# A change to a kernel

A Trainium2 kernel in Tile for eight cores. Each change is traced through the code before it is run; then its result is given, and at the end why.

## The inputs

From the reference program:

~~~python
kernel_name = 'mk_early_fusion_d1_tok_img1024_r4_6f1664'
~~~

The reference program's inputs, by name, type and shape, before any split over the cores:

~~~text
x: bfloat16 [16, 512, 256, 4]
txt: bfloat16 [16, 128, 256]
L0_tok_weight: bfloat16 [256, 4]
L0_tok_weighted_sum: bfloat16 [256, 256]
L0_attn_Wq: bfloat16 [256, 256]
L0_attn_bq: bfloat16 [256]
L0_attn_Wk: bfloat16 [256, 256]
L0_attn_bk: bfloat16 [256]
L0_attn_Wv: bfloat16 [256, 256]
L0_attn_bv: bfloat16 [256]
L0_attn_Wo: bfloat16 [256, 256]
L0_attn_bo: bfloat16 [256]
L0_ffn_sim_matrix: bfloat16 [256, 16]
L0_ffn_gates: bfloat16 [16]
L0_ffn_q_proj: bfloat16 [16, 256, 128]
L0_ffn_k_proj: bfloat16 [16, 256, 128]
L0_ffn_v_proj: bfloat16 [16, 256, 128]
L0_ffn_o_proj: bfloat16 [16, 128, 256]
~~~

## The kernel

This version passes the check below.

~~~python
import numpy as np
from concourse import bass, mybir
from concourse.libnrt import PhysicalAddress, get_dma_mask_from_physical, logical_to_physical_core_id
from concourse.masks import make_identity
ACT = mybir.ActivationFunctionType
OP = mybir.AluOpType
AX = mybir.AxisListType
F32 = mybir.dt.float32
BF = mybir.dt.bfloat16
CORES = ("core_a", "core_b", "hbm")
NB = 2
NT = 5
P = 128
def input_shard_spec():
    return {"x": (CORES, None, None, None), "txt": (CORES, None, None)}
def kernel(tc, ins, outs):
    nc = tc.nc
    out = outs[0]
    x, txt = ins["x"], ins["txt"]
    recv = nc.dram_tensor("recv", [8 * NB, NT * P, 256], BF)
    wdr = nc.dram_tensor("wdr", [NB * NT, 16 * P], BF)
    with tc.sbuf_pool(name="const", bufs=1) as cp, tc.sbuf_pool(name="work", bufs=2) as wp, \
            tc.psum_pool(name="ps", bufs=2) as pp:
        def two_k(name):
            return wp.tile([P, 1024], BF, name=name, tag="pT", bufs=16)
        def four_k(name):
            return wp.tile([P, 2048], BF, name=name, tag="wb", bufs=7)
        def bank2():
            return pp.tile([P, 2, 512], F32, tag="s", name="s")
        def acc():
            return pp.tile([P, 512], F32, tag="acc", name="acc", bufs=1)
        def mbank():
            return pp.tile([P, 512], F32, tag="m", name="m", bufs=2)
        def tbank(shape, dt=BF):
            return pp.tile(shape, dt, tag="t", name="t", bufs=1)
        xs = {(b, t): two_k(f"x{b}{t}") for b in range(NB) for t in range(4)}
        txts = cp.tile([P, NB, 256], BF, name="txts")
        stage = four_k("stage")
        ws_n = stage[:, 0:512].rearrange("p (h i) -> p h i", h=2)
        wbc = stage[:, 512:1536]
        wnat = four_k("wnat")
        wn = {n: wnat[:, 512 * i:512 * i + 512].rearrange("p (h i) -> p h i", h=2) for i, n in enumerate("qkvo")}
        def load_x(b, t):
            nc.sync.dma_start(out=xs[b, t][:], in_=x[b, t * P:(t + 1) * P, :, :].rearrange("p i d -> p (i d)"))
        def load_w(n):
            nc.scalar.dma_start(out=wn[n], in_=ins[f"L0_attn_W{n}"][:, :].rearrange("(h p) i -> p h i", p=P))
        ident = cp.tile([P, P], BF, name="ident")
        make_identity(nc, ident[:])
        nc.sync.dma_start(out=ws_n, in_=ins["L0_tok_weighted_sum"][:, :].rearrange("(h p) i -> p h i", p=P))
        nc.scalar.dma_start(out=wbc, in_=ins["L0_tok_weight"][:, :].rearrange("o d -> (o d)").partition_broadcast(P))
        load_x(0, 0)
        load_w("o")
        load_x(0, 1)
        bv = cp.tile([P, 2], BF, name="bv")
        nc.scalar.dma_start(out=bv[:], in_=ins["L0_attn_bv"][:].rearrange("(h p) -> p h", p=P))
        bo = cp.tile([P, 256], BF, name="bo")
        nc.scalar.dma_start(out=bo[:], in_=ins["L0_attn_bo"][:].partition_broadcast(P))
        load_x(0, 2)
        nc.scalar.dma_start(out=txts[:], in_=txt[:, :, :].rearrange("b p c -> p b c"))
        load_x(0, 3)
        for n in "qkv":
            load_w(n)
        brow = wp.tile([P, 8, P], BF, name="brow", tag="xw", bufs=5)[0:1, :, :].rearrange("p a c -> p (a c)").rearrange("p (n h d) -> p n h d", n=2, d=32)
        nc.vector.memset(brow[:, 0, :, :], 0.0)
        nc.vector.memset(brow[:, 1, :, :], 1.0)
        for n in range(2):
            nc.sync.dma_start(out=brow[:, n, :, 0:16], in_=ins["L0_attn_b" + "qk"[n]][:].rearrange("(o h d) -> o h d", o=1, d=16))
        for t in range(4):
            load_x(1, t)
        sim = cp.tile([P, 2, 16], BF, name="sim")
        nc.sync.dma_start(out=sim[:], in_=ins["L0_ffn_sim_matrix"][:, :].rearrange("(p h) e -> p h e", p=P))
        gt = cp.tile([P, 16], BF, name="gt")
        nc.sync.dma_start(out=gt[:], in_=ins["L0_ffn_gates"][:].partition_broadcast(P))
        wq, wk, wv = (cp.tile([P, 16, 2, 128], BF, name=f"moe_{n}") for n in "qkv")
        wo = cp.tile([P, 16, 256], BF, name="moe_o")
        for n, w in (("q", wq), ("k", wk), ("v", wv)):
            nc.sync.dma_start(out=w[:], in_=ins[f"L0_ffn_{n}_proj"][:, :, :].rearrange("e (p h) c -> p e h c", p=P))
        nc.sync.dma_start(out=wo[:], in_=ins["L0_ffn_o_proj"][:, :, :].rearrange("e h c -> h e c"))
        onesf = cp.tile([P, P], F32, name="onesf")
        nc.vector.memset(onesf[:], 1.0)
        mj = cp.tile([P, 4], F32, name="mj")
        nc.vector.memset(mj[:], 0.0)
        for j in range(4):
            nc.vector.memset(mj[32 * j:32 * j + 32, j:j + 1], 1.0)
        mhalf = cp.tile([P, 16], F32, name="mhalf")
        nc.gpsimd.memset(mhalf[:], -0.5)
        io16 = cp.tile([P, 16], F32, name="io16")
        nc.gpsimd.iota(io16[:], pattern=[[1, 16]], base=0, channel_multiplier=0, allow_small_or_imprecise_dtypes=True)
        def transposed(src, dst_view, eng):
            ps = tbank([P, 2, 2, P])
            for ch in range(2):
                for oh in range(2):
                    nc.tensor.transpose(ps[:, ch, oh, :], src[:, oh, ch * P:(ch + 1) * P], ident[:])
            eng(dst_view, ps)
        wc = four_k("wc")[:].rearrange("p (a d o) -> p a d o", a=2, d=4)
        wsT = cp.tile([P, 2, 256], BF, name="wsT")
        transposed(ws_n, wsT, lambda d, ps: nc.vector.tensor_copy(d[:], ps[:].rearrange("p a b c -> p a (b c)")))
        wbv = wbc.rearrange("p (o d) -> p d o", d=4)
        for ih in range(2):
            for d in range(4):
                nc.vector.tensor_mul(wc[:, ih, d, :], wsT[:, ih, :], wbv[:, d, :])
        wqkT = []
        for n in "qk":
            w = cp.tile([P, 2, 16, 32], BF, name=f"w{n}T")
            nc.gpsimd.memset(w[:], 0.0)
            ps = tbank([P, 2, 2, P])
            for ch in range(2):
                for oh in range(2):
                    nc.tensor.transpose(ps[:, ch, oh, :], wn[n][:, oh, ch * P:(ch + 1) * P], ident[:])
            for ch in range(2):
                nc.scalar.copy(w[:, ch, :, 0:16], ps[:, ch, :, :].rearrange("p a (h d) -> p (a h) d", d=16))
            wqkT.append(w)
        wvT = cp.tile([P, 2, 256], BF, name="wvT")
        woT = cp.tile([P, 2, 256], BF, name="woT")
        transposed(wn["v"], wvT, lambda d, ps: nc.scalar.copy(d[:], ps[:].rearrange("p a b c -> p a (b c)")))
        transposed(wn["o"], woT, lambda d, ps: nc.scalar.copy(d[:], ps[:].rearrange("p a b c -> p a (b c)")))
        bqkf = cp.tile([P, 2, 4], F32, name="bqkf")
        ps = tbank([P, 8], F32)
        for n in range(2):
            for g in range(4):
                nc.tensor.matmul(ps[:, 4 * n + g:4 * n + g + 1], lhsT=brow[0:1, n, 4 * g:4 * g + 4, :].rearrange("p a c -> p (a c)"),
                                 rhs=brow[0:1, 1, 0, 31:32], start=True, stop=True)
        nc.vector.tensor_copy(bqkf[:].rearrange("p a b -> p (a b)"), ps[:])
        b2 = cp.tile([P, 256], F32, name="b2")
        ps = acc()
        for ch in range(2):
            nc.tensor.matmul(ps[:, 0:256], lhsT=bv[:, ch:ch + 1].to_broadcast([P, P]), rhs=woT[:, ch, :], start=ch == 0, stop=ch == 1)
        nc.vector.tensor_add(b2[:], ps[:, 0:256], bo[:])
        simf = cp.tile([P, 2, 16], F32, name="simf")
        sn = cp.tile([P, 2, 16], BF, name="sn")
        snn = cp.tile([P, 16], F32, name="snn")
        sig = cp.tile([P, 16], F32, name="sig")
        nc.vector.tensor_mul(simf[:], sim[:], sim[:])
        ps = tbank([P, 16], F32)
        for ch in range(2):
            nc.tensor.matmul(ps[:], lhsT=onesf[:], rhs=simf[:, ch, :], start=ch == 0, stop=ch == 1)
        nc.vector.tensor_copy(snn[:], ps[:])
        nc.vector.tensor_scalar(snn[:], snn[:], 1e-24, None, op0=OP.max)
        nc.gpsimd.tensor_tensor(snn[:], snn[:], mhalf[:], op=OP.pow)
        nc.vector.tensor_mul(sn[:], sim[:], snn[:].unsqueeze(1).to_broadcast([P, 2, 16]))
        nc.scalar.activation(sig[:], gt[:], ACT.Tanh, scale=0.5)
        nc.vector.tensor_scalar(sig[:], sig[:], 0.5, 0.5, op0=OP.mult, op1=OP.add)
        hb = cp.tile([P, NB, NT, 256], F32, name="hb")
        xn1T = cp.tile([P, NB, 2, NT * P], BF, name="xn1T")
        qkT = cp.tile([P, NB, 2, 4, NT * P], BF, name="qkT")
        qT, kT = (qkT[:, :, n, :, :] for n in range(2))
        v = cp.tile([P, NB, NT, 16, 17], BF, name="v")
        nc.gpsimd.memset(v[:], 1.0)
        neg = cp.tile([P, P], F32, name="neg")
        nc.gpsimd.memset(neg[:], 0.0)
        nc.gpsimd.affine_select(out=neg[:], in_=neg[:], compare_op=OP.is_ge, fill=-1e30, base=0, pattern=[[-1, P]], channel_multiplier=1)
        ab = cp.tile([P, 2, NB, 4], F32, name="ab")
        fq = cp.tile([P, NB, NT * P], BF, name="fq")
        fk = cp.tile([P, NB, NT * P], BF, name="fk")
        fv = cp.tile([P, NB, NT, P], BF, name="fv")
        outs_sb = cp.tile([P, NB, NT, 256], BF, name="outs_sb")
        def norm_tile(src, dst, norm=False):
            st = wp.tile([P, 6], F32, name="st", bufs=4)
            mv = wp.tile([P, 2], F32, name="mv", bufs=4)
            va = wp.tile([P, 2], F32, name="va", bufs=4)
            rs = wp.tile([P, 2], F32, name="rs", bufs=4)
            nc.vector.bn_stats(st[:], src)
            nc.vector.bn_aggr(mv[:], st[:])
            n = 1 + norm
            nc.vector.tensor_scalar(va[:, 0:1], mv[:, 1:2], 1e-5, None, op0=OP.add)
            if norm:
                nc.vector.tensor_scalar(va[:, 1:2], mv[:, 1:2], 256.0, 1e-36, op0=OP.mult, op1=OP.max)
            nc.gpsimd.tensor_tensor(rs[:, 0:n], va[:, 0:n], mhalf[:, 0:n], op=OP.pow)
            nc.vector.tensor_scalar(dst, src, mv[:, 0:1], rs[:, 0:1], op0=OP.subtract, op1=OP.mult)
            if norm:
                rn = wp.tile([P, 1], F32, name="rn", bufs=4)
                nc.vector.tensor_scalar(rn[:], rs[:, 1:2], va[:, 0:1], rs[:, 0:1], op0=OP.mult, op1=OP.mult)
                nc.vector.tensor_scalar(rn[:], rn[:], 1e12, None, op0=OP.min)
                return rn
        now = [0.0]
        done = {}
        free = {"s": [0.0, 0.0], "acc": [0.0], "t": [0.0], "m": [0.0, 0.0], "pT": [0.0] * 8, "wb": [0.0] * 4}
        act = [0.0]
        dve = [0.0]
        def mm(out_, lhsT, rhs, start, stop):
            n = 1
            for d in rhs.shape[1:]:
                n *= d
            nc.tensor.matmul(out_, lhsT=lhsT, rhs=rhs, start=start, stop=stop)
            now[0] += max(n, 64) / 1950.0 + 0.003
        def tp(out_, in_):
            nc.tensor.transpose(out_, in_, ident[:])
            now[0] += P / 1950.0 + 0.003
        def take(tag):
            free[tag].sort()
            return free[tag].pop(0)
        def give(tag, after=0.0, n=1):
            free[tag] += [now[0] + after] * n
        def on_act(cost):
            act[0] = max(act[0], now[0] + 0.25) + cost
            return act[0] - now[0]
        def on_dve(cost, start=0.2):
            dve[0] = max(dve[0], now[0] + start) + cost
            return dve[0] - now[0] + 0.1
        def ready_at(w):
            t = 0.0
            for item in w:
                if isinstance(item, float):
                    t = max(t, item)
                elif isinstance(item, tuple):
                    if item not in done:
                        return None
                    t = max(t, done[item])
                else:
                    if not free[item]:
                        return None
                    t = max(t, min(free[item]))
            return t
        def run(procs):
            procs = [[g, ()] for g in procs]
            while procs:
                best, first = None, None
                for p in procs:
                    t = ready_at(p[1])
                    if t is None:
                        continue
                    if t <= now[0]:
                        best = p
                        break
                    if first is None or t < first:
                        first = t
                if best is None:
                    assert first is not None, [p[1] for p in procs]
                    now[0] = first
                    continue
                try:
                    best[1] = tuple(next(best[0]))
                except StopIteration:
                    procs.remove(best)
        def after(us):
            return now[0] + us
        def tok(b, t):
            if t < 4:
                tag = "t" if b else "s"
                yield [tag]
                take(tag)
                pt = tbank([P, 8, P])[:] if b else pp.tile([P, 2048], BF, tag="s", name="sx")[:, 0:1024].rearrange("p (a c) -> p a c", a=8)
                xv = xs[b, t][:].rearrange("p (h i d) -> p h d i", h=2, d=4)
                for ih in range(2):
                    for d in range(4):
                        tp(pt[:, ih * 4 + d, :], xv[:, ih, d, :])
                xT = wp.tile([P, 8, P], BF, name="xT", tag="xw", bufs=5)
                nc.scalar.copy(xT[:, 0:4, :], pt[:, 0:4, :])
                nc.vector.tensor_copy(xT[:, 4:8, :], pt[:, 4:8, :])
                lat = max(on_act(0.5), on_dve(0.35))
                give(tag, lat)
                give("pT")
                yield ["m", after(lat)]
                take("m")
                ph = mbank()
                for k in range(8):
                    mm(ph[:, 0:256], xT[:, k, :], wc[:, k // 4, k % 4, :], k == 0, k == 7)
                h = ph[:, 0:256]
            else:
                h = txts[:, b, :]
            xn = wp.tile([P, 256], BF, name="xn1", bufs=4)
            norm_tile(h, xn[:])
            on_dve(0.5)
            dve[0] += 0.5
            lat = on_dve(0.5) + 0.4
            nc.vector.tensor_add(hb[:, b, t, :], h, b2[:])
            if t < 4:
                give("m", on_dve(0.35))
            yield ["t", after(lat)]
            take("t")
            pt = tbank([P, 2, P])
            for ch in range(2):
                tp(pt[:, ch, :], xn[:, ch * P:(ch + 1) * P])
            nc.scalar.copy(xn1T[:, b, :, t * P:(t + 1) * P], pt[:])
            lat = on_act(0.3)
            give("t", lat)
            done["tok", b, t] = after(lat)
            if b == 1 and all(("tok", b, i) in done for i in range(NT)):
                give("wb")
        def qkv(b):
            yield [("tok", b, t) for t in range(NT)]
            for n in range(2):
                for g in range(4):
                    yield ["s"]
                    take("s")
                    ps = bank2()
                    pf = ps[:].rearrange("p a c -> p (a c)")
                    for lo, hi in ((0, 512), (512, 640)):
                        for ch in range(2):
                            mm(pf[:, lo:hi], wqkT[n][:, ch, 4 * g:4 * g + 4, :].rearrange("p a c -> p (a c)"), xn1T[:, b, ch, lo:hi], ch == 0, ch == 1)
                    dst = (qT, kT)[n][:, b, g, :]
                    nc.scalar.activation(dst, pf[:, 0:640], ACT.Identity, bias=bqkf[:, n, g:g + 1])
                    nc.vector.tensor_reduce(ab[:, n, b, g:g + 1], dst, axis=AX.X, op=OP.max, apply_absolute_value=True)
                    lat = on_act(0.7)
                    give("s", lat)
                    on_dve(0.75, lat)
            for t in range(NT):
                yield ["m"]
                take("m")
                ps = mbank()
                for ch in range(2):
                    mm(ps[:, 0:256], xn1T[:, b, ch, t * P:(t + 1) * P], wvT[:, ch, :], ch == 0, ch == 1)
                nc.vector.tensor_copy(v[:, b, t, :, 0:16], ps[:, 0:256].rearrange("p (h d) -> p h d", d=16))
                give("m", on_dve(0.35))
            nc.vector.tensor_mul(ab[:, 0, b, :], ab[:, 0, b, :], ab[:, 1, b, :])
            hd = wp.tile([P, 4, 4], F32, name="hd")
            nc.vector.tensor_mul(hd[:], ab[:, 0, b, :].unsqueeze(2).to_broadcast([P, 4, 4]), mj[:].unsqueeze(1).to_broadcast([P, 4, 4]))
            yield [after(on_dve(0.2)), "acc"]
            take("acc")
            ps = acc()
            mm(ps[:, 0:16], onesf[:], hd[:].rearrange("p a b -> p (a b)"), True, True)
            bd = wp.tile([P, 1], F32, name="bd")
            nc.vector.tensor_reduce(bd[:], ps[:, 0:16], axis=AX.X, op=OP.max)
            fl = wp.tile([P, 1], mybir.dt.int32, name="fl")
            nc.vector.tensor_scalar(fl[:], bd[:], 300.0, None, op0=OP.is_le)
            lat = on_dve(0.2)
            give("acc", lat)
            yield [after(lat + 0.3)]
            fix(b, fl)
            done["q", b] = after(0.3)
        def fix(b, fl):
            safe = nc.values_load(fl[0:1, 0:1], engines=[mybir.EngineType.PE, mybir.EngineType.DVE], min_val=0, max_val=1)
            with tc.If(safe < 1):
                for qt in range(NT):
                    nk = (qt + 1) * P
                    mx = wp.tile([P, 4, 4, 32], BF, name="mx", bufs=1)
                    nc.vector.memset(mx[:], 0.0)
                    for h in range(16):
                        g, j = h // 4, h % 4
                        qh = wp.tile([P, P], BF, name="qh")
                        nc.vector.tensor_scalar(qh[:], qT[:, b, g, qt * P:nk], mj[:, j:j + 1], None, op0=OP.mult)
                        ps = bank2()
                        pf = ps[:].rearrange("p a c -> p (a c)")
                        for lo, hi in ((0, min(nk, 512)), (512, nk)):
                            if lo < hi:
                                nc.tensor.matmul(pf[:, lo:hi], lhsT=qh[:], rhs=kT[:, b, g, lo:hi], start=True, stop=True)
                        nc.vector.tensor_add(pf[:, nk - P:nk], pf[:, nk - P:nk], neg[:])
                        nc.vector.tensor_reduce(mx[:, g, j, 16:17], pf[:, 0:nk], axis=AX.X, op=OP.max, negate=True)
                    pt = tbank([P, 4, P])
                    for g in range(4):
                        nc.tensor.transpose(pt[:, g, :], mx[:, g, :, :].rearrange("p a c -> p (a c)"), ident[:])
                    nc.vector.tensor_add(qT[:, b, :, qt * P:nk], qT[:, b, :, qt * P:nk], pt[:])
        pT = {}
        def scores(b):
            yield [("q", b)]
            for qt in range(NT):
                qz = wp.tile([P, 4, 4, P], BF, name="qz", bufs=3)
                for j in range(4):
                    eng = nc.gpsimd if j > 1 and qt else nc.vector
                    eng.tensor_scalar(qz[:, :, j, :], qT[:, b, :, qt * P:(qt + 1) * P], mj[:, j:j + 1], None, op0=OP.mult)
                lat = on_dve(0.4 if qt else 0.8)
                if qt == 0:
                    yield [after(lat)]
                for kt in reversed(range(qt + 1)):
                    for gp in range(2):
                        yield ["s", "pT"]
                        take("s")
                        take("pT")
                        ps = bank2()
                        for gg in range(2):
                            g = 2 * gp + gg
                            mm(ps[:, gg, :], kT[:, b, g, kt * P:(kt + 1) * P], qz[:, g, :, :].rearrange("p j q -> p (j q)"), True, True)
                        dst = two_k("pT")[:]
                        pT[b, qt, gp, kt] = dst.rearrange("p (g j q) -> p g j q", g=2, j=4)
                        nc.scalar.activation(dst, ps[:].rearrange("p a c -> p (a c)"), ACT.Exp, scale=0.25)
                        if kt == qt:
                            nc.gpsimd.affine_select(out=dst, in_=dst, compare_op=OP.is_ge, fill=0.0, base=0,
                                                    pattern=[[0, 8], [1, P]], channel_multiplier=-1)
                        give("s", on_act(0.91) + 0.1)
                done["exp", b, qt] = act[0] + (1.3 if qt == 0 else 0.2)
        wb = {}
        xT2 = {}
        def chain(b, t):
            yield [("exp", b, t), "acc"]
            take("acc")
            po = acc()
            pv = po[:, 0:272].rearrange("p (h d) -> p h d", d=17)
            for h in range(16):
                for kt in range(t + 1):
                    mm(pv[:, h, :], pT[b, t, h // 8, kt][:, h // 4 % 2, h % 4, :], v[:, b, kt, h, :], kt == 0, kt == t)
                if h % 8 == 7:
                    give("pT", 0.1, t + 1)
                if h % 4 == 3 and h < 15:
                    yield []
            rc = wp.tile([P, 16, 1], F32, name="rc")
            nc.vector.reciprocal(rc[:], pv[:, :, 16:17])
            at = wp.tile([P, 256], BF, name="at")
            nc.vector.tensor_mul(at[:].rearrange("p (h d) -> p h d", d=16), pv[:, :, 0:16], rc[:].to_broadcast([P, 16, 16]))
            lat = on_dve(0.5)
            give("acc", lat)
            yield [after(lat), "t"]
            take("t")
            pt = tbank([P, 2, P])
            for ch in range(2):
                tp(pt[:, ch, :], at[:, ch * P:(ch + 1) * P])
            aT = wp.tile([P, 2, P], BF, name="aT")
            nc.vector.tensor_copy(aT[:], pt[:])
            lat = on_dve(0.2)
            give("t", lat)
            yield [after(lat), "acc"]
            take("acc")
            ph = acc()
            for ch in range(2):
                mm(ph[:, 0:256], aT[:, ch, :], woT[:, ch, :], ch == 0, ch == 1)
            nc.vector.tensor_add(hb[:, b, t, :], ph[:, 0:256], hb[:, b, t, :])
            give("acc", on_dve(0.35))
            xn = wp.tile([P, 256], BF, name="xn2")
            n2 = norm_tile(hb[:, b, t, :], xn[:], norm=True)
            on_dve(0.6)
            yield [after(on_dve(0.6, 2.0)), "t"]
            take("t")
            pt = tbank([P, 2, P])
            xv = xn[:].rearrange("p (c h) -> p h c", h=2)
            for ch in range(2):
                tp(pt[:, ch, :], xv[:, ch, :])
            xT = xT2[b, t] = wp.tile([P, 2, P], BF, name="xn2T", bufs=10)
            nc.vector.tensor_copy(xT[:], pt[:])
            lat = on_dve(0.2)
            give("t", lat)
            yield [after(lat), "acc"]
            take("acc")
            pl = acc()
            for ch in range(2):
                mm(pl[:, 0:16], xT[:, ch, :], sn[:, ch, :], ch == 0, ch == 1)
            lg = wp.tile([P, 16], F32, name="lg")
            nc.vector.scalar_tensor_tensor(lg[:], in0=pl[:, 0:16], scalar=n2[:], in1=sig[:], op0=OP.mult, op1=OP.subtract)
            give("acc", on_dve(0.15))
            m8 = wp.tile([P, 8], F32, name="m8")
            i8 = wp.tile([P, 8], mybir.dt.uint32, name="i8")
            nc.vector.max_with_indices(m8[:], i8[:], lg[:])
            ie = wp.tile([P, 2], F32, name="ie")
            nc.vector.tensor_copy(ie[:], i8[:, 0:2])
            fb = wp.tile([P, 16], F32, name="fb")
            f2 = wp.tile([P, 16], F32, name="f2")
            nc.vector.tensor_scalar(f2[:], io16[:], ie[:, 1:2], None, op0=OP.is_equal)
            nc.vector.scalar_tensor_tensor(fb[:], in0=io16[:], scalar=ie[:, 0:1], in1=f2[:], op0=OP.is_equal, op1=OP.add)
            ia = wp.tile([P, 1], F32, name="ia")
            nc.vector.tensor_scalar(ia[:], m8[:, 0:1], 0.0, None, op0=OP.is_le)
            mk = wp.tile([P, 16], F32, name="mk")
            nc.vector.tensor_scalar(mk[:], lg[:], 0.0, None, op0=OP.is_gt)
            nc.vector.scalar_tensor_tensor(mk[:], in0=fb[:], scalar=ia[:], in1=mk[:], op0=OP.mult, op1=OP.add)
            gm = wp.tile([P, 1], F32, name="gm")
            nc.vector.tensor_scalar(gm[:], m8[:, 0:1], 0.0, -1.0, op0=OP.max, op1=OP.mult)
            nc.vector.tensor_scalar(lg[:], lg[:], 0.0, None, op0=OP.max)
            nc.scalar.activation(lg[:], lg[:], ACT.Exp, bias=gm[:])
            ws = wp.tile([P, 1], F32, name="ws")
            we = wp.tile([P, 16], F32, name="we")
            nc.vector.scalar_tensor_tensor(we[:], in0=lg[:], scalar=1.0, in1=mk[:], op0=OP.mult, op1=OP.mult, accum_out=ws[:])
            nc.vector.reciprocal(ws[:], ws[:])
            wbf = wp.tile([P, 16], BF, name="wbf")
            nc.vector.tensor_scalar(wbf[:], we[:], ws[:], None, op0=OP.mult)
            on_dve(1.0)
            yield [after(on_dve(0.3, 2.8) + 0.3), "t", "wb"]
            take("t")
            take("wb")
            pw = tbank([16, P])
            tp(pw[:], wbf[:])
            wt = wp.tile([16, P], BF, name="wt")
            nc.vector.tensor_copy(wt[:], pw[:])
            give("t", on_dve(0.15))
            i = b * NT + t
            nc.sync.dma_start(out=wdr[i, :].rearrange("(e t) -> e t", e=16), in_=wt[:])
            w = wb[b, t] = four_k("wb")[:].rearrange("p (e t) -> p e t", e=16)
            nc.sync.dma_start(out=w.rearrange("p e t -> p (e t)"), in_=wdr[i, :].partition_broadcast(P))
            done["w", b, t] = after(8.5)
        def moe(b):
            for t in range(NT):
                yield [("w", b, t)]
                w = wb[b, t]
                xT = xT2[b, t]
                xw = []
                for i in range(4):
                    xw.append(wp.tile([P, 4, 2, P], BF, name="xw", bufs=5))
                    nc.vector.tensor_mul(xw[i][:], xT[:].unsqueeze(1).to_broadcast([P, 4, 2, P]), w[:, 4 * i:4 * i + 4, :].unsqueeze(2).to_broadcast([P, 4, 2, P]))
                yield [after(on_dve(2.4))]
                for n, wt in enumerate((wq, wk, wv)):
                    yield ["m"]
                    take("m")
                    ps = mbank()
                    for i in range(32):
                        if i % 8 == 0 and i:
                            yield []
                        a, m = wt[:, i // 2, i % 2, :], xw[i // 8][:, i // 2 % 4, i % 2, :]
                        if n == 2:
                            a, m = m, a
                        mm(ps[:, 0:P], a, m, i == 0, i == 31)
                    dst = fv[:, b, t, :] if n == 2 else (fq, fk)[n][:, b, t * P:(t + 1) * P]
                    nc.scalar.copy(dst, ps[:, 0:P])
                    give("m", 0.6)
            done["moe", b] = after(0.6)
        sc = float(1.0 / np.sqrt(128.0))
        def ffn(b, t):
            yield [("moe", b), "s"]
            take("s")
            ps = bank2()
            pf = ps[:].rearrange("p a c -> p (a c)")
            for lo, hi in ((0, 512), (512, 640)):
                mm(pf[:, lo:hi], fq[:, b, t * P:(t + 1) * P], fk[:, b, lo:hi], True, True)
            m = wp.tile([P, 1], F32, name="fm")
            nc.vector.tensor_reduce(m[:], pf[:, 0:640], axis=AX.X, op=OP.max)
            nc.vector.tensor_scalar(m[:], m[:], -sc, None, op0=OP.mult)
            pr = wp.tile([P, 640], BF, name="pr")
            rsum = wp.tile([P, 1], F32, name="rsum", bufs=4)
            nc.scalar.activation(pr[:], pf[:, 0:640], ACT.Exp, scale=sc, bias=m[:], accum_out=rsum[:])
            nc.vector.reciprocal(rsum[:], rsum[:])
            lat = on_dve(0.8) + 0.9
            give("s", lat)
            yield [after(lat + 0.1), "t"]
            take("t")
            pt = tbank([P, NT, P])
            for kt in range(NT):
                tp(pt[:, kt, :], pr[:, kt * P:(kt + 1) * P])
            fpT = wp.tile([P, NT, P], BF, name="fpT")
            nc.scalar.copy(fpT[:], pt[:])
            give("t", 1.1)
            yield [after(1.2), "acc"]
            take("acc")
            po = acc()
            for kt in range(NT):
                mm(po[:, 0:P], fv[:, b, kt, :], fpT[:, kt, :], kt == 0, kt == NT - 1)
            oT = wp.tile([P, P], BF, name="oT")
            nc.scalar.copy(oT[:], po[:, 0:P])
            give("acc", 0.6)
            ow = wp.tile([P, 16, P], BF, name="ow", bufs=2)
            for i in range(2):
                (nc.gpsimd if i else nc.vector).tensor_mul(ow[:, 8 * i:8 * i + 8, :], oT[:].unsqueeze(1).to_broadcast([P, 8, P]), wb[b, t][:, 8 * i:8 * i + 8, :])
            give("wb", 2.0)
            on_dve(0.6, 0.6)
            yield [after(2.0), "m"]
            take("m")
            pe = mbank()
            for e in range(16):
                mm(pe[:, 0:256], ow[:, e, :], wo[:, e, :], e == 0, e == 15)
                if e % 4 == 3 and e < 15:
                    yield []
            nc.vector.scalar_tensor_tensor(outs_sb[:, b, t, :], in0=pe[:, 0:256], scalar=rsum[:], in1=hb[:, b, t, :], op0=OP.mult, op1=OP.add)
            give("m", 0.8)
            nc.sync.dma_start(out=out[b, t * P:(t + 1) * P, :], in_=outs_sb[:, b, t, :])
            done["out", b, t] = now[0]
        def routes(arm, r):
            base = arm.logical - arm.logical % 8
            dst = logical_to_physical_core_id(base, arm.node_id_4)
            mask = get_dma_mask_from_physical(logical_to_physical_core_id(base + r, arm.node_id_4), dst)
            return [i for i in range(16) if mask >> i & 1][:4], PhysicalAddress.from_phys(dst, node_id=arm.node_id_4)
        def send(c, s, b, t0, t1):
            for arm in tc.SwitchCoreId([mybir.EngineType.Pool], n=128):
                r = arm.logical % 8
                if r:
                    eng, pa = routes(arm, r)
                    c.remote_dma(recv[r * NB + b, t0 * P:t1 * P, :].rearrange("(t p) c -> p t c", p=P),
                                 outs_sb[:, b, t0:t1, :], remote_sem=c.sems[s], pid=pa.pnc, routing_id=pa.rid,
                                 dma_engine_mask=sum(1 << i for i in eng))
                elif s == 0:
                    c.wait_entry_barrier(synchronizes=[recv[:, :, :]])
        def collect(c, pieces):
            for arm in tc.SwitchCoreId([mybir.EngineType.Pool, mybir.EngineType.SP], n=128):
                for s, b, t0, t1 in pieces if arm.logical % 8 == 0 else ():
                    c.wait_inc(c.sems[s], sum(len(routes(arm, r)[0]) for r in range(1, 8)), acquire=[recv[:, :, :]])
                    tok = slice(t0 * P, t1 * P)
                    nc.sync.dma_start(out=out[:, :, :].rearrange("(r b) t c -> r b t c", b=NB)[1:8, b, tok, :],
                                      in_=recv[:, :, :].rearrange("(r b) t c -> r b t c", b=NB)[1:8, b, tok, :])
        def sends(c, s_, b, t0, t1):
            yield [("out", b, t) for t in range(t0, t1)]
            send(c, s_, b, t0, t1)
            done["sent", s_] = after(6.0)
        def collects(c, pieces):
            yield [("sent", p[0]) for p in pieces]
            collect(c, pieces)
        with tc.collective(replica_groups=[list(range(8))], sems=5, shared_outs=[recv[:, :, :]]) as c:
            with tc.manual_schedule(engines={mybir.EngineType.PE}):
                procs = [tok(0, t) for t in (4, 0, 1, 2, 3)] + [qkv(0), scores(0)]
                procs += [tok(1, t) for t in (4, 0, 1, 2, 3)] + [qkv(1), scores(1)]
                procs += [chain(b, t) for b in range(NB) for t in range(NT)]
                procs += [moe(0)] + [ffn(0, t) for t in range(NT)] + [sends(c, 0, 0, 0, NT), moe(1), collects(c, [(0, 0, 0, NT)])]
                procs += [ffn(1, t) for t in range(NT)]
                procs += [sends(c, t, 1, 0 if t == 1 else t, t + 1) for t in range(1, NT)]
                run(procs)
            collect(c, [(t, 1, 0 if t == 1 else t, t + 1) for t in range(1, NT)])
~~~

## The check

Each version is built for the chip and then run in the instruction-level simulator with its race detector on. The run must end, and the outputs must be finite and agree with the reference within bounds. A version can fail by a data race, a semaphore race, a deadlock, NaN or inf, wrong values, a read of memory that it has not written, or a refusal by the build. The simulator fills memory that was never written with NaN and refuses most reads of bytes that still belong to an earlier tile. Tile gives a tile its slot at its first write; tiles of one tag take their slots in the order in which the code first writes them, while other ready work may be reordered; a deadlock over slots is found when the kernel is built.

## Change 1, to the kernel above

~~~diff
--- before.py
+++ after.py
@@ -86,6 +86,11 @@
         nc.gpsimd.memset(mhalf[:], -0.5)
         io16 = cp.tile([P, 16], F32, name="io16")
         nc.gpsimd.iota(io16[:], pattern=[[1, 16]], base=0, channel_multiplier=0, allow_small_or_imprecise_dtypes=True)
+        warm = pp.tile([P, 512], F32, tag="acc", name="warm", bufs=1)
+        wsrc = cp.tile([P, 512], BF, name="wsrc")
+        nc.vector.memset(wsrc[:], 0.0)
+        for _ in range(16):
+            nc.tensor.matmul(warm[:], lhsT=wsrc[:, 0:P], rhs=wsrc[:], start=True, stop=True)
         def transposed(src, dst_view, eng):
             ps = tbank([P, 2, 2, P])
             for ch in range(2):
@@ -99,47 +104,17 @@
         for ih in range(2):
             for d in range(4):
                 nc.vector.tensor_mul(wc[:, ih, d, :], wsT[:, ih, :], wbv[:, d, :])
-        wqkT = []
-        for n in "qk":
-            w = cp.tile([P, 2, 16, 32], BF, name=f"w{n}T")
+        wqkT = [cp.tile([P, 2, 16, 32], BF, name=f"w{n}T") for n in "qk"]
+        for w in wqkT:
             nc.gpsimd.memset(w[:], 0.0)
-            ps = tbank([P, 2, 2, P])
-            for ch in range(2):
-                for oh in range(2):
-                    nc.tensor.transpose(ps[:, ch, oh, :], wn[n][:, oh, ch * P:(ch + 1) * P], ident[:])
-            for ch in range(2):
-                nc.scalar.copy(w[:, ch, :, 0:16], ps[:, ch, :, :].rearrange("p a (h d) -> p (a h) d", d=16))
-            wqkT.append(w)
         wvT = cp.tile([P, 2, 256], BF, name="wvT")
         woT = cp.tile([P, 2, 256], BF, name="woT")
-        transposed(wn["v"], wvT, lambda d, ps: nc.scalar.copy(d[:], ps[:].rearrange("p a b c -> p a (b c)")))
-        transposed(wn["o"], woT, lambda d, ps: nc.scalar.copy(d[:], ps[:].rearrange("p a b c -> p a (b c)")))
         bqkf = cp.tile([P, 2, 4], F32, name="bqkf")
-        ps = tbank([P, 8], F32)
-        for n in range(2):
-            for g in range(4):
-                nc.tensor.matmul(ps[:, 4 * n + g:4 * n + g + 1], lhsT=brow[0:1, n, 4 * g:4 * g + 4, :].rearrange("p a c -> p (a c)"),
-                                 rhs=brow[0:1, 1, 0, 31:32], start=True, stop=True)
-        nc.vector.tensor_copy(bqkf[:].rearrange("p a b -> p (a b)"), ps[:])
         b2 = cp.tile([P, 256], F32, name="b2")
-        ps = acc()
-        for ch in range(2):
-            nc.tensor.matmul(ps[:, 0:256], lhsT=bv[:, ch:ch + 1].to_broadcast([P, P]), rhs=woT[:, ch, :], start=ch == 0, stop=ch == 1)
-        nc.vector.tensor_add(b2[:], ps[:, 0:256], bo[:])
         simf = cp.tile([P, 2, 16], F32, name="simf")
         sn = cp.tile([P, 2, 16], BF, name="sn")
         snn = cp.tile([P, 16], F32, name="snn")
         sig = cp.tile([P, 16], F32, name="sig")
-        nc.vector.tensor_mul(simf[:], sim[:], sim[:])
-        ps = tbank([P, 16], F32)
-        for ch in range(2):
-            nc.tensor.matmul(ps[:], lhsT=onesf[:], rhs=simf[:, ch, :], start=ch == 0, stop=ch == 1)
-        nc.vector.tensor_copy(snn[:], ps[:])
-        nc.vector.tensor_scalar(snn[:], snn[:], 1e-24, None, op0=OP.max)
-        nc.gpsimd.tensor_tensor(snn[:], snn[:], mhalf[:], op=OP.pow)
-        nc.vector.tensor_mul(sn[:], sim[:], snn[:].unsqueeze(1).to_broadcast([P, 2, 16]))
-        nc.scalar.activation(sig[:], gt[:], ACT.Tanh, scale=0.5)
-        nc.vector.tensor_scalar(sig[:], sig[:], 0.5, 0.5, op0=OP.mult, op1=OP.add)
         hb = cp.tile([P, NB, NT, 256], F32, name="hb")
         xn1T = cp.tile([P, NB, 2, NT * P], BF, name="xn1T")
         qkT = cp.tile([P, NB, 2, 4, NT * P], BF, name="qkT")
@@ -202,7 +177,7 @@
             for item in w:
                 if isinstance(item, float):
                     t = max(t, item)
-                elif isinstance(item, tuple):
+                elif isinstance(item, tuple) or item == "prep":
                     if item not in done:
                         return None
                     t = max(t, done[item])
@@ -234,6 +209,51 @@
                     procs.remove(best)
         def after(us):
             return now[0] + us
+        def prep():
+            for n, dst in (("o", woT), ("q", wqkT[0]), ("k", wqkT[1]), ("v", wvT)):
+                yield ["m"]
+                take("m")
+                ps = mbank()[:].bitcast(BF)[:, 0:512].rearrange("p (a b c) -> p a b c", a=2, b=2)
+                for ch in range(2):
+                    for oh in range(2):
+                        tp(ps[:, ch, oh, :], wn[n][:, oh, ch * P:(ch + 1) * P])
+                for ch in range(2):
+                    if n in "qk":
+                        nc.scalar.copy(dst[:, ch, :, 0:16], ps[:, ch, :, :].rearrange("p a (h d) -> p (a h) d", d=16))
+                    else:
+                        nc.scalar.copy(dst[:, ch, :], ps[:, ch, :, :].rearrange("p a c -> p (a c)"))
+                give("m", on_act(0.5))
+                if n == "o":
+                    yield ["acc", act[0] + 0.1]
+                    take("acc")
+                    ps = acc()
+                    for ch in range(2):
+                        mm(ps[:, 0:256], bv[:, ch:ch + 1].to_broadcast([P, P]), woT[:, ch, :], ch == 0, ch == 1)
+                    nc.vector.tensor_add(b2[:], ps[:, 0:256], bo[:])
+                    give("acc", on_dve(0.35))
+                    yield ["acc"]
+                    take("acc")
+                    ps = acc()
+                    for n in range(2):
+                        for g in range(4):
+                            mm(ps[:, 4 * n + g:4 * n + g + 1], brow[0:1, n, 4 * g:4 * g + 4, :].rearrange("p a c -> p (a c)"),
+                               brow[0:1, 1, 0, 31:32], True, True)
+                    nc.vector.tensor_copy(bqkf[:].rearrange("p a b -> p (a b)"), ps[:, 0:8])
+                    give("acc", on_dve(0.1))
+            done["prep"] = after(on_act(0.0))
+        def prep_router():
+            nc.vector.tensor_mul(simf[:], sim[:], sim[:])
+            yield ["acc"]
+            take("acc")
+            ps = acc()
+            for ch in range(2):
+                mm(ps[:, 0:16], onesf[:], simf[:, ch, :], ch == 0, ch == 1)
+            nc.vector.tensor_scalar(snn[:], ps[:, 0:16], 1e-24, None, op0=OP.max)
+            give("acc", on_dve(0.1))
+            nc.gpsimd.tensor_tensor(snn[:], snn[:], mhalf[:], op=OP.pow)
+            nc.vector.tensor_mul(sn[:], sim[:], snn[:].unsqueeze(1).to_broadcast([P, 2, 16]))
+            nc.scalar.activation(sig[:], gt[:], ACT.Tanh, scale=0.5)
+            nc.vector.tensor_scalar(sig[:], sig[:], 0.5, 0.5, op0=OP.mult, op1=OP.add)
         def tok(b, t):
             if t < 4:
                 tag = "t" if b else "s"
@@ -278,7 +298,7 @@
             if b == 1 and all(("tok", b, i) in done for i in range(NT)):
                 give("wb")
         def qkv(b):
-            yield [("tok", b, t) for t in range(NT)]
+            yield ["prep"] + [("tok", b, t) for t in range(NT)]
             for n in range(2):
                 for g in range(4):
                     yield ["s"]
@@ -346,9 +366,9 @@
             for qt in range(NT):
                 qz = wp.tile([P, 4, 4, P], BF, name="qz", bufs=3)
                 for j in range(4):
-                    eng = nc.gpsimd if j > 1 and qt else nc.vector
+                    eng = nc.vector
                     eng.tensor_scalar(qz[:, :, j, :], qT[:, b, :, qt * P:(qt + 1) * P], mj[:, j:j + 1], None, op0=OP.mult)
-                lat = on_dve(0.4 if qt else 0.8)
+                lat = on_dve(0.85)
                 if qt == 0:
                     yield [after(lat)]
                 for kt in reversed(range(qt + 1)):
@@ -568,8 +588,8 @@
             collect(c, pieces)
         with tc.collective(replica_groups=[list(range(8))], sems=5, shared_outs=[recv[:, :, :]]) as c:
             with tc.manual_schedule(engines={mybir.EngineType.PE}):
-                procs = [tok(0, t) for t in (4, 0, 1, 2, 3)] + [qkv(0), scores(0)]
-                procs += [tok(1, t) for t in (4, 0, 1, 2, 3)] + [qkv(1), scores(1)]
+                procs = [tok(0, t) for t in (0, 1, 2, 3, 4)] + [prep(), qkv(0), scores(0)]
+                procs += [tok(1, t) for t in range(NT)] + [qkv(1), prep_router(), scores(1)]
                 procs += [chain(b, t) for b in range(NB) for t in range(NT)]
                 procs += [moe(0)] + [ffn(0, t) for t in range(NT)] + [sends(c, 0, 0, 0, NT), moe(1), collects(c, [(0, 0, 0, NT)])]
                 procs += [ffn(1, t) for t in range(NT)]
~~~

### Trace

1. The hunks in the diff's order.
 - (a) After `io16`: a PSUM tile `warm` under tag `acc`, an SBUF tile `wsrc` (1024 bytes per partition), a memset, and 16 matmuls.
 - (b) The setup blocks that filled `wqkT`, `wvT`, `woT`, `bqkf`, `b2`, `snn`, `sn`, `sig` are removed. The tiles stay, and so do the memsets of `wqkT`.
 - (c) `ready_at` accepts the string `"prep"` as a key of `done`.
 - (d) New generators `prep()` (tags `m`, `acc`) and `prep_router()` (tag `acc`).
 - (e) `qkv` first waits for `"prep"`.
 - (f) The `qz` multiplications all go to `nc.vector`, and the time estimate changes.
 - (g) The `procs` order: `tok(0, t)` in order 0,1,2,3,4, then `prep()`; `prep_router()` after `qkv(1)`.

2. Hunk (a). `wsrc` is memset before `lhsT=wsrc[:, 0:P], rhs=wsrc[:]`, so its reads are covered. Each output is 512 fp32, one 2 KiB bank, which the Trainium skill's PSUM page allows for one matmul. All 16 use `start=True` and are on one engine. Does the one-slot tag `acc` block? `warm` has no reader and is written before any `acc()` tile, so its slot is released after the last warm matmul. Closed.

3. Space for `wsrc`, in bytes per partition with small tiles rounded to 32.
 - The const pool: `moe_q/k/v` 24576, `moe_o` 8192, `hb` 10240, `xn1T` 5120, `qkT` 20480, `v` 5440, `fq`+`fk`+`fv` 7680, `outs_sb` 5120, `wqkT` 4096, `wsT`+`wvT`+`woT` 3072, and 4544 for the rest: 98560. With `wsrc`, 99584.
 - The work pool: `pT` 32768, `wb` 28672, `xw` 10240, `qz` 12288, `ow` 8192, `xn2T` 5120, `pr`+`fpT` 5120, `xn1` 2048, and 7936 for the rest: 112384.
 - The total is 211968. The SBUF page gives 224 KiB less 16 KiB of scratch, about 208 KiB. It fits by about 850 bytes.

4. Hunk (b): which reads of the removed results remain, and who writes them now?
 - `wqkT`, `wvT` and `bqkf` are read in `qkv`, which now yields `["prep"] + ...`; `done["prep"]` is set on the last line of `prep`.
 - `woT` is read in `chain`, which waits for `("exp", b, t)`. That needs `("q", b)`, hence `qkv`, hence `prep`. Closed.
 - `sn` and `sig` are read in `chain`, written in `prep_router`.
 - `b2` is read in `tok`: `nc.vector.tensor_add(hb[:, b, t, :], h, b2[:])`. Its only writer is now `nc.vector.tensor_add(b2[:], ps[:, 0:256], bo[:])` inside `prep`. `tok` has no wait for `prep`. Is the writer still traced first? Step 5 runs the loop.

5. `run` by hand. Every process begins with wait `()`, for which `ready_at` returns 0.0. The loop takes the first process in list order with `t <= now[0]`.
 - Trip 1: `tok(0,0)` is advanced and yields `["s"]`.
 - Trip 2: `tok(0,0)` again (`free["s"] = [0.0, 0.0]`). Eight transposes cost about 0.069 each, so `now` is 0.549. `on_act(0.5)` gives act 1.299; it yields `["m", 1.299]`.
 - Trips 3 and 4: `tok(0,1)` yields `["s"]`, then takes the second slot; `now` is 1.098, act is 1.848, and it waits for 1.848.
 - Trip 5: `tok(0,0)` needs 1.299 and `tok(0,1)` needs 1.848; `tok(0,2)` has `()` and yields `["s"]`, whose earliest time is 1.299.
 - Trip 6: `tok(0,3)` does the same.
 - Trip 7: `tok(0,4)` has `()`, and is ready. `prep()` stands after it in `procs`, so it has not been advanced once.

6. What trip 7 traces. In `tok(0,4)` the test `t < 4` is false, so no yield precedes the body: `h = txts[:, b, :]`, `norm_tile(h, xn[:])`, then `nc.vector.tensor_add(hb[:, b, t, :], h, b2[:])`. The first yield, `["t", after(lat)]`, comes only after that. So this read of all 256 columns of `b2` is issued before any instruction that writes `b2`.
 Does the order depend on the estimates? No: `tok(0,4)` precedes `prep()` in the list and its first wait is always ready, so it is always advanced before `prep`.

7. Could an earlier line write `b2`? After the diff only `b2 = cp.tile([P, 256], F32, name="b2")` remains in the setup, and a `tile()` call writes nothing. Could Tile's reordering rescue it? Tile orders accesses by the traced order: a read traced before a write makes the later write wait for the read, not the reverse. `manual_schedule` names only PE and does not change that. The read of unwritten bytes is met on every schedule.

8. In `prep`, when would the write come? After `woT` is copied it yields `["acc", act[0] + 0.1]`, so two further advances are needed. `tok(0,0)` becomes ready at 1.299 and, being earlier in the list, wins whenever both are ready. Whatever happens there, step 6 already stands.

9. Remaining parts of `prep`. `mbank()[:].bitcast(BF)[:, 0:512]` is 1024 bytes of one bank, written by bf16 transposes with contiguous 128-element runs; the PSUM page lets transposes write the input dtype. The inner `for n in range(2)` rebinds `n` only after its last use in that iteration, and the outer loop sets it again. The `brow` tile has five slots in tag `xw`; the first `xT` tiles take others, and its own slot can be released only after the `bqkf` matmuls. By the time a fifth `xT` wants a slot, earlier ones may be released; the printed waits show no certain cycle.

10. `prep_router`: `simf` is written before its matmul; `snn` reads PSUM from `nc.vector`, which is legal, and `pow` on gpsimd reads SBUF only. It stands before `chain` in the list and starts with `()`, so it is advanced long before `chain` reads `sn` after `("exp", 0, 0)`. Closed.

11. Hunks (c) and (f). `"prep"` is looked up in `done`, never in `free`, so the string is handled. The `qz` products move to VectorE with the same operands, `qT` and the scalar `mj`, all in SBUF starting at partition 0. Closed.

12. Weighing. Space, banks, dtypes and the router setup close. One fault stands, and it is certain: trip 7 of `run` traces `tok(0,4)`'s addition of `b2` before `prep` has traced any write of it. It is met at the first use, ahead of any value comparison. NaN reaching `hb` would be the consequence if the read itself were let through, and a complaint about a tile without a slot is a less likely form. The forecast is a read of memory that was never written.

Verdict before the run: it reads memory that it has not written, or goes out of bounds (chance of passing: 3 in 100).

### Result

The version read memory that it had not written, or went out of bounds.

~~~text
concourse.bass_interp.WorkerFailure: Worker process crashed during simulation: 1 (exit code 1), 2 (exit code 1), 3 (exit code 1), 4 (exit code 1), 5 (exit code 1), 6 (exit code 1), 7 (exit code 1), 8 (exit code 1)
Worker 1 raised RuntimeError: Attempt to read data for sbuf tensor b2_209 (id: 39) accessed memory that's uninitialized
(The other workers' errors are in this exception's `raised`, and on stderr.)
~~~

## Trying a fix

Step 6 found this fault: the message's `b2_209` is the tile `b2`, read by `tok(0,4)` before `prep` writes it. Every `tok` needs a wait on that write, joined to its `m` wait where it has one so that no bank is held meanwhile; `prep()` moves first to supply it early.

~~~diff
--- before.py
+++ after.py
@@ -231,4 +231,5 @@
                         mm(ps[:, 0:256], bv[:, ch:ch + 1].to_broadcast([P, P]), woT[:, ch, :], ch == 0, ch == 1)
                     nc.vector.tensor_add(b2[:], ps[:, 0:256], bo[:])
+                    done["b2", 0] = now[0]
                     give("acc", on_dve(0.35))
                     yield ["acc"]
@@ -271,5 +272,5 @@
                 give(tag, lat)
                 give("pT")
-                yield ["m", after(lat)]
+                yield ["m", ("b2", 0), after(lat)]
                 take("m")
                 ph = mbank()
@@ -278,4 +279,5 @@
                 h = ph[:, 0:256]
             else:
+                yield [("b2", 0)]
                 h = txts[:, b, :]
             xn = wp.tile([P, 256], BF, name="xn1", bufs=4)
@@ -589,5 +591,5 @@
         with tc.collective(replica_groups=[list(range(8))], sems=5, shared_outs=[recv[:, :, :]]) as c:
             with tc.manual_schedule(engines={mybir.EngineType.PE}):
-                procs = [tok(0, t) for t in (0, 1, 2, 3, 4)] + [prep(), qkv(0), scores(0)]
+                procs = [prep()] + [tok(0, t) for t in (0, 1, 2, 3, 4)] + [qkv(0), scores(0)]
                 procs += [tok(1, t) for t in range(NT)] + [qkv(1), prep_router(), scores(1)]
                 procs += [chain(b, t) for b in range(NB) for t in range(NT)]
~~~

Both `tok` paths now trace their read of `b2` after its write, and the tuple key is already handled by `ready_at`. The new risk is PE order: `xn1` has four slots, and five tiles await transposes twice in a hand run, but no bank they hold is needed first. The `brow` slot is freed before the fifth `xT`. Space is unchanged. A second fault hidden behind the first remains possible. Chance of passing: 82 in 100.

The patched version passed the check.

The pass confirms that each traced read of `b2` now follows its write; the patched version was not run on a chip. The patch cures the fault. It gives up the change's order, in which the `tok(0, t)` processes began ahead of `prep()`, and no run tested that move apart from the waits. `sn` and `sig` still rest on list order: `chain` yields no key set by `prep_router`. The forecast's slot counts were not tested separately.

## Why change 1 failed

The rule comes from the code's `run` and from Tile keeping dependences in traced order: a reader needs a yielded key that is set after the write, unless list order already forces the write first. Before the change, `b2` was filled in straight-line setup, ahead of every process.

A chip would be harmed: the `tensor_add` would put whatever bytes lie in `b2` into `hb`, which `chain` adds to and the output includes. Not run.

The trace in hindsight. Steps 5 and 6 decided it: `tok(0,4)` reaches its addition before `prep()` is advanced. A false statement is in step 8: "so two further advances are needed". The first advance stops at `yield ["m"]`, the second reaches `yield ["acc", act[0] + 0.1]` and the third writes `b2`. Counted from the copy of `woT`, as the step counts, one further advance is needed. Step 3's margin was not what failed, since the build got as far as simulation. Step 9 leaves the `xw` slots at "no certain cycle"; the failing version reached simulation and the patched version passed, so the build found no slot deadlock in either.

To carry over. When setup is moved into a generator that a list scheduler traces, check for every reader of its results that the write is traced first. A yielded key set after the write, directly or through other keys, can force this, and so can the order of the list. Include the arms that reach the read without any yield.
